# A change to a kernel

A Trainium2 kernel in Tile. Each change is traced through the code before it is run; then its result is given, and at the end why.

## The inputs

The reference program's inputs, by name, type and shape:

~~~text
x: float32 [8, 16, 256, 256]
L0_conv_weights: float32 [3, 3, 16, 8, 16]
L1_conv_base_weight: float32 [16, 16, 9, 9]
L1_conv_spline_weight: float32 [16, 16, 9, 9, 8]
L1_conv_spline_scaler: float32 [16, 16, 9, 9]
L1_conv_bias_weight: float32 [16]
L2_conv_Wq: float32 [256, 256]
L2_conv_bq: float32 [256]
L2_conv_Wk: float32 [256, 256]
L2_conv_bk: float32 [256]
L2_conv_Wv: float32 [256, 256]
L2_conv_bv: float32 [256]
L3_conv_weight: float32 [16, 16, 3, 3]
~~~

## The kernel

This version passes the check below. Parts that the changes do not touch are left out, as marked.

~~~python
import heapq
from contextlib import ExitStack
import numpy as np
import concourse.bass as bass
import concourse.tile as tile
from concourse import mybir
from concourse._compat import with_exitstack
F32 = mybir.dt.float32
AF = mybir.ActivationFunctionType
ALU = mybir.AluOpType
AX = mybir.AxisListType
PSUM = bass.MemoryType.PSUM
DRAM = bass.MemoryType.DRAM
B, C, H, W = 8, 16, 256, 256
P = 128
# ... lines 16 to 20 left out
def _consts():
# ... lines 22 to 24 left out
    unfold = np.zeros((4, 2, C, 2, 2, P), np.float32)
    for h in range(2):
        for k in range(4):
            unfold[k, h, :, h, k % 2] = 0.5 * (np.arange(C)[:, None] == lo[None, :])
    sel = np.stack([16 * g + 8 * h + hi[:, None] == np.arange(32)[None, :] for g in range(2) for h in range(2)], 1)
    spread = np.zeros((4, 2, 2, 8, 2, 2, 8, C), np.float32)
# ... lines 31 to 34 left out
    diff = np.zeros((B, C, C, B), np.float32)
    for i in range(C):
# ... lines 37 to 40 left out
    parts = {
# ... lines 42 to 60 left out
    at = 0
    cols = []
    for name, a in parts.items():
# ... lines 64 to 73 left out
def _ident3():
    a = np.zeros((4, 2, C, 3, 2, C, 2), np.float32)
    for c in range(C):
# ... lines 77 to 82 left out
def _embedding():
    n = 256
    pos = np.arange(C * n, dtype=np.float32)[:, None]
# ... lines 86 to 88 left out
    emb = np.zeros((C * n, n), np.float32)
    emb[:, 0::2] = np.sin(ang)
    emb[:, 1::2] = np.cos(ang)
    emb = emb.reshape(C, 2, P, 2, 8, 16)
    return np.ascontiguousarray(emb.transpose(2, 1, 0, 4, 3, 5)).reshape(P, 2, C, n)
def _layout(w0, bw, sw, sc, bias, wq, bq, wk, bk, wv, bv, w3):
    w0 = w0.reshape(3, 3, C, P)
    wide = np.zeros((2, 2, 4, C, 2, P), np.float32)
# ... lines 97 to 108 left out
    sw = sw.transpose(1, 4, 2, 3, 0).reshape(C, 2, 4, 81 * C).transpose(0, 2, 1, 3).reshape(64, 2 * 81 * C)
    sw = np.concatenate([sw, sw])
    sc = np.broadcast_to(sc.transpose(1, 2, 3, 0).reshape(1, C, 1, 81 * C), (2, C, 4, 81 * C)).reshape(P, 81 * C)
    bt = bw.transpose(1, 2, 3, 0).reshape(C, 9, 3, 3, C)
    main = np.zeros((4, C, 9, 3, 2, C), np.float32)
# ... lines 114 to 122 left out
    l3 = np.zeros((4, 2, C, 3, 2, C, 2), np.float32)
# ... lines 124 to 131 left out
    made = dict(l0=l0, sw=sw, sc=sc, main=main, b1=b1, qk=qk, v=v, bqk=bqk, b2v=b2v, l3=l3)
    return {k: np.ascontiguousarray(a, np.float32) for k, a in made.items()}
class _Buf:
    def __init__(self, kind, make):
        self.kind, self.make, self.tile, self.left = kind, make, None, 0
    def __call__(self):
        if self.tile is None:
            self.tile = self.make()
# ... lines 140 to 154 left out
class _Op:
    __slots__ = ("engine", "us", "run", "lag", "mode", "bufs", "after", "left", "rank")
class _Order:
    def __init__(self, places, period, times):
        self.period, self.times = period, times
        self.free = dict(places)
        self.wrote, self.read = {}, {}
    def op(self, engine, us, run, reads, writes, lag=0.0, mode=None):
        o = _Op()
        o.engine, o.us, o.run, o.lag, o.mode = engine, us, run, lag, mode
        o.after = []
        before = {}
# ... lines 167 to 169 left out
        for k in writes:
            if k in self.wrote:
                before[self.wrote[k]] = 1
            before.update(dict.fromkeys(self.read.get(k, ())))
        before.pop(o, None)
# ... lines 175 to 182 left out
        o.bufs = list(dict.fromkeys(k[0] for k in [*reads, *writes] if isinstance(k[0], _Buf)))
        for b in o.bufs:
            b.left += 1
        return o
    def run(self, sets):
        ready = []
        for n, ops in enumerate(sets):
            for m, o in enumerate(reversed(ops), 1):
# ... lines 191 to 194 left out
        while ready:
            held = []
            while True:
                rank, o = heapq.heappop(ready)
                take = {}
                for b in o.bufs:
# ... lines 201 to 207 left out
            for b in o.bufs:
# ... lines 209 to 212 left out
            for b in o.bufs:
# ... lines 214 to 219 left out
class _Net:
    def __init__(self, ctx, tc, d, out):
        self.tc, self.nc, self.d, self.out = tc, tc.nc, d, out
        self.const = ctx.enter_context(tc.tile_pool(name="const", bufs=1))
        self.dram = ctx.enter_context(tc.tile_pool(name="scratch", bufs=1, space=DRAM))
# ... lines 225 to 229 left out
        self.x1 = self.dram.tile([16, B, C, 10, 2, W], F32, name="x1")
        self.x1p = self.dram.tile([B, 2, C, H // 2 + 1, W], F32, name="x1p")
        self.x2 = [self.dram.tile([C, 8, 16, 16, 2, 16], F32, name=f"x2_{b}") for b in range(B)]
        self.x3 = [self.dram.tile([8, C, 16, 2, WP], F32, name=f"x3_{b}") for b in range(B)]
# ... lines 234 to 236 left out
        at = _CONST[names[0]][0]
# ... lines 238 to 281 left out
    def stats_bc(self, st, less, name, sels=("same_lo",)):
        nc, tc = self.nc, self.tc
        pool = self.const
        with tc.tile_pool(name=f"{name}_ps", bufs=1, space=PSUM) as psum:
            mv = pool.tile([P, 2], F32, name=f"{name}_mv")
            sq = pool.tile([P, 1], F32, name=f"{name}_sq")
            nc.vector.tensor_reduce(mv, st, AX.X, ALU.add)
            nc.vector.tensor_scalar(mv, mv, 1.0 / (H * W), None, ALU.mult)
            nc.vector.tensor_tensor(sq, mv[:, 0:1], mv[:, 0:1], ALU.mult)
            nc.vector.tensor_tensor(mv[:, 1:2], mv[:, 1:2], sq, ALU.subtract)
# ... lines 292 to 294 left out
    def stats0(self):
# ... lines 296 to 298 left out
        with tc.tile_pool(name="s0", bufs=3) as pool, tc.tile_pool(name="s0s", bufs=1) as one:
            st = one.tile([P, n * 8, 6], F32, name="st0")
# ... lines 301 to 305 left out
            with tc.tile_pool(name="g0_ps", bufs=1, space=PSUM) as psum:
                mv = one.tile([P, 2], F32, name="g0_mv")
                nc.vector.bn_aggr(mv, st.rearrange("p n s -> p (n s)"))
                m, r = self.combine(one, psum, self.k["pair"], mv[:, 0:1], mv[:, 1:2], "g0")
# ... lines 310 to 318 left out
    def layer0(self, wd, bd, less0, tiles=range(TILES)):
# ... lines 320 to 322 left out
        with ExitStack() as st:
            one = st.enter_context(tc.tile_pool(name="l0_one", bufs=1))
            self.constants(one, "fold", "ident")
            sbuf = st.enter_context(tc.tile_pool(name="l0_sb", bufs=2))
            psum = st.enter_context(tc.tile_pool(name="l0_ps", bufs=1, space=PSUM))
            w0 = one.tile([P, 6 * P], F32, name="w0")
# ... lines 329 to 331 left out
            tiny = one.tile([P, 1], F32, name="tiny")
# ... lines 333 to 341 left out
            for i in range(2):
                t = one.tile([P, 4, WP], F32, name=f"dn{i}")
                nc.vector.memset(t, 0.0)
                ring.append(t)
            for row in (0, H + 1):
# ... lines 347 to 353 left out
                nc.sync.dma_start(
                    out=self.x1p[:, row and 1, :, row and H // 2, :], in_=ring[0][:, 0, 0:W]
                )
            nc.sync.dma_start(out=self.d0[(H + 2) * ROW :].unsqueeze(0), in_=ring[0][0:1, 0, 0:16])
            places = dict(io=1, kt=2, kr=2, v=6, sq=2, f=2, ls=3, e=2, rs=2, s=3, pr=2, dd=4)
            banks = dict(x=3, u=2)
            order = _Order({**places, **banks}, 48, TIMES)
            def buf(kind, shape, name=None):
                pool = psum if kind in banks else sbuf
                n = {**places, **banks}[kind]
                return _Buf(kind, lambda: pool.tile(shape, F32, name=name or kind, tag=kind, bufs=n))
# ... lines 365 to 388 left out
            def work(i):
# ... lines 390 to 394 left out
                res = buf("io", [P, 2, 512], "res")
                v = [buf("v", [P, 8, 512]) for _ in range(2)]
                def votes(h, j):
# ... lines 398 to 420 left out
                    def rest():
                        for g in range(2):
                            for n in range(2):
                                at = slice(64 * g + 32 * n, 64 * g + 32 * n + 32)
# ... lines 425 to 443 left out
                def votes_wide(h, kt, j, g):
                    ps = buf("x", [P, 2, 512], "cv")
                    def products():
# ... lines 447 to 450 left out
                        for n in range(2):
                            a = 4 * g + 2 * n
                            at = slice(n * 64, n * 64 + 64)
# ... lines 454 to 486 left out
                def squash(s, read):
                    n2 = buf("u", [P, P], "n2")
                    f = buf("f", [P, 4, P])
                    for h in range(2):
                        sq = buf("sq", [P, 512])
                        def square(h=h, sq=sq):
                            nc.scalar.activation(rows(sq()), s(h), AF.Square)
                        def add(h=h, sq=sq):
                            for k in range(4):
                                nc.tensor.matmul(
                                    n2()[32 * k : 32 * k + 32],
                                    fold[:, h, :],
                                    sq()[:, k * P : k * P + P],
# ... lines 500 to 502 left out
                        op("ACT", 0.65, square, read(0) + read(1), [(sq, 0), (f, h)])
                        op("PE", 0.5, add, [(sq, 0)], [(n2, 0)], mode="c32")
# ... lines 505 to 528 left out
                def factor(f, h, also=()):
                    fb = buf("x", [P, 2, 512], "fb")
                    def products():
                        for b in also:
                            b()
                        for n in range(2):
                            for j in range(2):
                                at = slice(64 * j, 64 * j + 64)
# ... lines 537 to 545 left out
                def logits(s, read, f, before):
                    pl = buf("u", [P, 512], "pl")
                    for h in range(2):
# ... lines 549 to 552 left out
                        for g in range(2):
                            n = 4 - g
                            pr = buf("pr", [P, 4, 512])
                            def multiply(h=h, g=g, n=n, p=p, pr=pr):
                                nc.vector.tensor_tensor(
                                    pr()[:, :n].rearrange("p n (r w) -> p n r w", w=W),
                                    v[h]()[:, 4 * g : 4 * g + n].rearrange("p n (r w) -> p n r w", w=W),
                                    p()[:, :, 0:W].unsqueeze(1).to_broadcast([P, n, 2, W]),
# ... lines 561 to 581 left out
                    if before:
                        more = buf("sq", [P, 512])
# ... lines 584 to 594 left out
                def softmax(ls):
# ... lines 596 to 598 left out
                    rs = buf("rs", [P, 512])
# ... lines 600 to 604 left out
                    def less():
                        mx = e()[:, 4, 0:4]
                        nc.vector.tensor_reduce(mx, lg().rearrange("p k a q -> p k q a"), AX.X, ALU.max)
                        nc.vector.tensor_tensor(
                            lg(), lg(), mx.unsqueeze(2).to_broadcast([P, 4, 8, 16]), ALU.subtract
# ... lines 610 to 612 left out
                    def share():
# ... lines 614 to 616 left out
                        nc.vector.tensor_tensor(
                            e()[:, :4], lg(), sm.unsqueeze(2).to_broadcast([P, 4, 8, 16]), ALU.mult
# ... lines 619 to 629 left out
                    op("ACT", 0.6, lambda: nc.scalar.copy(rs(), rt()), [(rt, 0)], [(rs, 0)])
                    return rs
                def weighted(rs):
                    s = buf("s", [P, 2, 2, W])
                    for h in range(2):
                        def term(images, h=h):
                            rb = [buf("x", [P, 2, 512], "rb") if len(a) == 2 else buf("u", [P, 1, 512], "r6") for a in images]
                            def products():
                                for pair, r in zip(images, rb):
                                    for n, a in enumerate(pair):
                                        g, j = a // 4, (0, 2, 1, 3)[a % 4]
                                        at = slice(32 * j, 32 * j + 32)
                                        nc.tensor.matmul(
                                            r()[:, n], spread[at, g, h, :], rs()[at], start=True, stop=True
                                        )
                            op("PE", 1.25, products, [(rs, 0)], [(r, 0) for r in rb] + [(s, "turn")], mode="r32")
                            out = []
                            for pair, r in zip(images, rb):
# ... lines 648 to 682 left out
                    t = weighted(softmax(ls))
                    s, read = (lambda h, t=t: t()[:, :, h]), (lambda h, t=t: [(t, h)])
                    f = squash(s, read)
                def fetch_res():
                    nc.sync.dma_start(
                        out=res().rearrange("p h x -> p (h x)"), in_=xf[:, i * 1024 : i * 1024 + 1024]
                    )
                op("SP", 0.5, fetch_res, [(before, 0)], [(res, 0)], lag=6.0)
                for h in range(2):
                    fb = factor(f, h)
                    def scale(h=h, fb=fb):
                        nc.vector.tensor_tensor(s(h), s(h), fb()[:, :, 0:W], ALU.mult)
                    def add(h=h):
                        nc.gpsimd.tensor_tensor(s(h), s(h), rows(res()[:, h]), ALU.add)
                    op("DVE", 0.72, scale, [(fb, 0)] + read(h), read(h))
                    op("POOL", 1.3, add, [(res, 0)] + read(h), read(h))
                for h in range(2):
                    sq = buf("sq", [P, 512])
                    def measure(h=h, sq=sq):
                        at = slice(2 * i + h, 2 * i + h + 1)
                        x = t()[:, h].rearrange("p r w -> p (r w)")
                        for n, power in enumerate((AF.Identity, AF.Square)):
                            nc.scalar.activation(sq(), x, power, bias=less0, accum_out=stats[:, n, at])
                    op("ACT", 1.4, measure, read(0) + read(1), [(sq, 0)])
                def store():
                    r, n = 4 * i % 8, i // 2
                    def place(n, at):
                        return self.x1[n // 2, :, :, at, n % 2, :].rearrange("b c r w -> (b c) r w")
                    for h in range(2):
                        nc.sync.dma_start(out=place(n, slice(r + 1 + h, r + 5, 2)), in_=t()[:, h])
                        nc.sync.dma_start(
                            out=self.x1p[:, 1 - h, :, 2 * i + h : 2 * i + h + 2].rearrange("b c m w -> b c (m w)"),
                            in_=t()[:, h].rearrange("p r w -> p (r w)"),
                        )
                    if r and n < 31:
                        nc.sync.dma_start(out=place(n + 1, slice(0, 1)), in_=t()[:, 1, 1:2])
                    elif not r and n:
                        nc.sync.dma_start(out=place(n - 1, slice(9, 10)), in_=t()[:, 0, 0:1])
                op("SP", 2.0, store, read(0) + read(1), [], lag=6.0)
                return ops
            first = []
            for i in range(2):
                prepare(i, lambda *a, **k: first.append(order.op(*a, **k)))
            with tc.manual_schedule():
                order.run([first] + [work(i) for i in tiles])
            return stats, less0
    def layer1(self, bc, bc4, images=range(B), strips=range(16)):
        nc, tc = self.nc, self.tc
        with ExitStack() as st:
            one = st.enter_context(tc.tile_pool(name="l1_one", bufs=1))
            tw = one.tile([P, 2, 2, 3, 2, C], F32, name="tw")
            wm = one.tile([P, 3, 2 * C], F32, name="wm")
            sbuf = st.enter_context(tc.tile_pool(name="l1_sb", bufs=1))
            psum = st.enter_context(tc.tile_pool(name="l1_ps", bufs=1, space=PSUM))
            b1 = one.tile([P, 1], F32, name="b1")
            sd = one.tile([P, 8], F32, name="sd")
            nc.vector.tensor_scalar(sd, bc4[:, 1, :], 1.0 / GRID_H, None, ALU.mult)
            bd = one.tile([P, 8], F32, name="bd")
            nc.vector.tensor_tensor(bd, bc4[:, 0, :], sd, ALU.mult)
            nc.vector.tensor_scalar(bd, bd, -1.0, self.k["middle"], ALU.mult, ALU.add)
            xm = one.tile([P, 8], F32, name="xm")
            nc.vector.reciprocal(xm, sd)
            nc.vector.tensor_scalar(xm, xm, self.k["middle"], -1.0, ALU.mult, ALU.mult)
            nc.vector.tensor_tensor(xm, xm, bc4[:, 0, :], ALU.add)
            bz = one.tile([P, 8], F32, name="bz")
            nc.vector.tensor_tensor(bz, bc[:, 0, :], bc[:, 1, :], ALU.mult)
            nc.vector.tensor_scalar(bz, bz, -1.0, None, ALU.mult)
            minus2 = one.tile([P, 1], F32, name="minus2")
            nc.vector.memset(minus2, -2.0)
            pad, keep = self.k["pad"], self.k["keep"]
            lost = one.tile([P, 2, 2], F32, name="lost")
            for end in range(2):
                k = keep[:, 2 + end : 3 + end]
                nc.vector.tensor_scalar(lost[:, end], pad, k, None, ALU.mult)
                nc.vector.tensor_tensor(lost[:, end], pad, lost[:, end], ALU.subtract)
            ring = [one.tile([P, 2, 9, WP], F32, name=f"bases{i}") for i in range(3)]
            sring = []
            for i in range(4):
                s = one.tile([P, 2, WP], F32, name=f"silu{i}")
                nc.gpsimd.memset(s, 0.0)
# ... lines 763 to 769 stand in the diff
            todo = [(b, j) for b in images for j in strips]
            assert len(strips) % 2 == 0
            xrs, raws, ress, parts, to_square = {}, {}, {}, {}, {}
# ... lines 773 to 787 stand in the diff
                for r, to in zip((0, 2), raws[n]):
                    for at, row, k in ((0, r + 4, 4), (64, r, 4)) if n % 2 else ((0, r, 8),):
                        nc.sync.dma_start(
                            out=to[at : at + 16 * k].rearrange("p k w -> p (k w)"),
                            in_=self.x1[j, b, :, row : row + k].rearrange("c r k w -> r c (k w)"),
                        )
            def fetch_res(n):
                b, j = todo[n]
                res = ress[n] = make("res", [P, 2, W])
                nc.sync.dma_start(
# ... lines 798 to 810 stand in the diff
            def clip(n):
                for part in parts[n]:
                    d = part[0]
                    for kind, end in (("a", 2.0), ("e", 1.0)):
                        q = make(kind, [P, 1024])[:, : d.shape[1]]
                        nc.vector.tensor_scalar(q, d, end, end, ALU.min, ALU.subtract)
                        part.append(q)
            def square(n):
                if to_square[n]:
                    part, q, scale = to_square[n].pop(0)
                    sq = make("sq", [P, 1024])[:, : q.shape[1]]
                    nc.scalar.activation(sq, q, AF.Square, scale=scale)
                    part.append(sq)
            def squares(n):
# ... lines 825 to 841 stand in the diff
                    if end is not None:
                        for kind in range(2):
                            row = t[:, kind, p, 1 : 1 + W]
# ... lines 845 to 851 stand in the diff
                    s = sring[n % 2 * 2 + k]
                    nc.scalar.activation(
                        s[:, :, 1 : 1 + W], raw, AF.Silu, bias=bz[:, b : b + 1], scale=bc[:, 1, b : b + 1]
                    )
                    if j == 15 * k:
                        row = s[:, k, 1 : 1 + W]
                        nc.vector.tensor_scalar(row, row, keep[:, k : k + 1], None, ALU.mult)
            def mm(i, n, k, lhs, rhs, start=False, stop=False):
                out = bases_ps[i % 2][32 * n : 32 * n + 32]
                nc.tensor.matmul(
                    out if k is None else out[:, k], lhs, rhs, start=start, stop=stop, skip_group_check=True
                )
            def products(i, kind, q):
                j = todo[i][1]
                cur = ring[i % 3]
                both = cur[:, kind, 0:8].rearrange("p (k m) w -> p k m w", k=2)
                for dx in range(3):
                    lhs = tw[:, kind, q, dx].rearrange("p r o -> p (r o)")
                    cols = slice(dx, dx + W)
                    start = not (q or kind or dx or i % 2)
                    stop = bool(i % 2 and q and kind and dx == 2)
                    for n in range(4):
                        if n + q < 4:
                            mm(i, n, None, lhs, both[:, :, n + q, cols], start, stop)
                        else:
                            mm(i, n, 0, lhs, cur[:, kind, 4, cols], stop=stop)
                            last = cur[:, kind, 8] if j == 15 else ring[(i + 1) % 3][:, kind, 0]
                            mm(i, n, 1, lhs, last[:, cols], stop=stop)
            def silu_products(i):
                for dx in range(3):
                    for n in range(4):
                        for k in (i, i + 1):
                            half = n // 2 ^ k % 2
                            at = slice(64 * half, 64 * half + 64)
                            src = sring[k % 2 * 2 + n % 2]
                            mm(
                                k, n, None, wm[at, dx], src[at, :, dx : dx + W], bool(k % 2 and not dx), dx == 2 and not k % 2
                            )
            def evict(n):
                b, j = todo[n]
                ps, res = bases_ps[n % 2], ress.pop(n)
                y = make("y", [P, 16, 2, 16])
                for k in range(2):
                    nc.vector.scalar_tensor_tensor(
                        y[:, :, k],
                        ps[:, k].rearrange("p (n j) -> p n j", j=16),
                        b1,
                        res[:, k].rearrange("p (n j) -> p n j", j=16),
                        ALU.add,
                        ALU.add,
                    )
                nc.vector.bn_stats(stats[:, b, j, :], y.rearrange("p n k j -> p (n k j)"))
                nc.sync.dma_start(
                    out=self.x2[b][:, :, j].rearrange("c r n k j -> r c (n k j)"),
                    in_=y.rearrange("p n k j -> p (n k j)"),
                )
                if j == 15:
                    nc.vector.bn_aggr(self.mv2[:, :, b], stats[:, b].rearrange("p n s -> p (n s)"))
            def edges(i):
                for kind in range(2):
                    for col in (0, WP - 1):
                        nc.gpsimd.tensor_copy(
                            ring[i][:, kind, :, col : col + 1],
                            pad[:, kind : kind + 1].unsqueeze(1).to_broadcast([P, 9, 1]),
                        )
            N = len(todo)
            with tc.manual_schedule():
                at1, at2 = (ring[i].rearrange("p k m w -> p (k m w)") for i in (1, 2))
                sw, sc, main = at2[:, :2592], at2[:, 2592:3888], at1[:, :864]
                ws = one.tile([P, 2, 3, 3, C], F32, name="ws")
                wf = ws.rearrange("p k h w o -> p (k h w o)")
                fetch_rows(0)
                for name, t in (("sw", sw), ("sc", sc)):
                    nc.sync.dma_start(out=t, in_=self.d[name])
                fetch_raw(0)
                for name, t in (("main", main), ("b1", b1)):
                    nc.sync.dma_start(out=t, in_=self.d[name])
                fetch_rows(1)
                fetch_res(0)
                fetch_raw(1)
                edges(0)
                distances(0)
                clip(0)
                squares(0)
                for k in range(2):
                    part = sw[:, k * 1296 : k * 1296 + 1296]
                    (nc.vector, nc.gpsimd)[k].tensor_tensor(part, part, sc, ALU.mult)
                ps, pm = (t.rearrange("p k w -> p (k w)") for t in bases_ps)
                for k in range(2):
                    for m in range(9):
                        nc.tensor.matmul(
                            ps[:, k * 144 : k * 144 + 144],
                            self.k["ident"],
                            sw[:, k * 1296 + m * 144 : k * 1296 + m * 144 + 144],
                            start=m == 0,
                            stop=m == 8,
                        )
                for m in range(9):
                    nc.tensor.matmul(
# ... lines 951 to 958 stand in the diff
                        nc.vector.tensor_scalar(wf, wf, 1.0 / 6.0, None, ALU.mult)
                        nc.vector.memset(tw, 0.0)
                        for k in range(2):
                            for q in range(2):
                                for h in range(2):
                                    for ro in range(2):
                                        dh = 2 * q + h - ro
                                        if 0 <= dh < 3:
                                            lanes = slice(64 * h, 64 * h + 64)
                                            nc.vector.tensor_copy(tw[lanes, k, q, :, ro, :], ws[lanes, k, dh])
                        nc.vector.tensor_copy(wm.rearrange("p d m -> p (d m)"), pm[:, :96])
                        edges(1)
                        edges(2)
                    if n + 1 < N:
# ... lines 973 to 980 stand in the diff
                        if n + 2 < N:
                            fetch_raw(n + 2)
                        if n + 1 < N:
                            fetch_res(n + 1)
                    steps = self.ahead1(n, N, images, bases_ps)
                    if 1 <= n <= N:
                        for kind, q in ((0, 0), (1, 0), (0, 1), (1, 1)):
                            if (kind, q) == (1, 1) and steps and steps[0][0] == "PE":
                                steps.pop(0)[2]()
                            products(n - 1, kind, q)
                        for step in steps:
                            step[2]()
                        if n % 2:
                            silu_products(n - 1)
                    if n + 1 < N:
                        clip(n + 1)
                        squares(n + 1)
    def ahead1(self, n, N, images, ps):
        if n == 6:
            for name, t in self.w2.items():
                self.nc.sync.dma_start(out=t, in_=self.d[name])
            self.nc.sync.dma_start(out=self.emb0, in_=self.d["emb"][:, :, 0])
        k = n - (N - 13)
        if 0 <= k < 8 and N > 32:
            self.patch(images[0], k % 2, k // 2 * 4, 4)
        if k == 0:
            at = iter([ps[(n + m) % 2].rearrange("p k w -> p (k w)") for m in (0, 1, 4)])
            self.bc2, self.steps = self.stats2_steps(self.small, "g2a", lambda: lambda t=next(at): t)
        slots = ((0, 2), (2, 4), (4, 5), (5, 7), (7, 9))
        return self.steps[slice(*slots[k])] if 0 <= k < len(slots) else []
    def norm_steps(self, pool, name, bank, avg, mean, var):
        nc = self.nc
        n = mean.shape[1]
        m, e, v, r, t = (pool.tile([P, n], F32, name=f"{name}_{k}") for k in "mevrt")
        p, q = bank(), bank()
        def center():
            nc.vector.tensor_copy(m, p()[:, :n])
            nc.vector.tensor_tensor(e, mean, m, ALU.subtract)
            nc.vector.tensor_tensor(e, e, e, ALU.mult)
            nc.vector.tensor_tensor(e, e, var, ALU.add)
        def root():
            nc.scalar.activation(r, v, AF.Ln)
            nc.scalar.activation(r, r, AF.Exp, scale=-0.5)
        def polish():
            nc.vector.tensor_tensor(t, r, r, ALU.mult)
            nc.vector.tensor_tensor(t, t, v, ALU.mult)
            nc.vector.tensor_scalar(t, t, -0.5, 1.5, ALU.mult, ALU.add)
            nc.vector.tensor_tensor(r, r, t, ALU.mult)
        return (m, r), [
            ("PE", 0.6, lambda: nc.tensor.matmul(p()[:, :n], avg, mean, start=True, stop=True), [p]),
            ("DVE", 0.8, center, [p]),
            ("PE", 0.6, lambda: nc.tensor.matmul(q()[:, :n], avg, e, start=True, stop=True), [q]),
            ("DVE", 0.2, lambda: nc.vector.tensor_scalar(v, q()[:, :n], EPS, None, ALU.add), [q]),
            ("ACT", 3.0, root, []),
            ("DVE", 0.8, polish, []),
        ]
    def stats2_steps(self, pool, name, bank):
        nc = self.nc
        mv = self.mv2
        (m, r), steps = self.norm_steps(pool, name, bank, self.k["group"], mv[:, 0], mv[:, 1])
        dg = pool.tile([P, 2, 8, 16], F32, name="g2_dg")
        out = pool.tile([P, 2, 8, 16], F32, name=f"{name}_bc")
        p = bank()
        def turn():
            for i, t in enumerate((m, r)):
                nc.vector.tensor_tensor(
                    dg[:, i],
                    self.k["row0"].unsqueeze(1).to_broadcast([P, 8, 16]),
                    t.unsqueeze(2).to_broadcast([P, 8, 16]),
                    ALU.mult,
                )
        return out, steps + [
            ("DVE", 0.6, turn, []),
            (
                "PE",
                1.2,
                lambda: nc.tensor.matmul(
                    p()[:, :256], self.k["ones"], dg.rearrange("p i b c -> p (i b c)"), start=True, stop=True
                ),
                [p],
# ... lines 1061 to 1063 left out
    def stats3_steps(self, pool, name, bank):
        nc = self.nc
        mv = self.st3[1]
        e, own, dg, out, nm, bias = (
            pool.tile([P, n], F32, name=f"{name}_{k}")
            for k, n in dict(e3=P, own=2, dg=16, bc=16, nm=8, bias=8).items()
# ... lines 1070 to 1077 left out
        def columns():
            for i, a in enumerate((mv[:, 0], e)):
# ... lines 1080 to 1087 left out
        def sums():
            for q in range(4):
                at = slice(32 * q, 32 * q + 32)
# ... lines 1091 to 1113 left out
    def early2(self, pool):
        self.w2 = {
            name: pool.tile(shape, F32, name=f"w2_{name}")
            for name, shape in dict(qk=[P, 2, 512], v=[P, 2, 256], bqk=[P, 512], b2v=[P, 2]).items()
        }
        self.x30 = pool.tile([P, 33 * WP], F32, name="pt0")
        self.pt = [self.x30[:, : C * 512].rearrange("p (h c r f) -> p h c r f", h=2, c=C, r=8)]
# ... lines 1121 to 1137 left out
    def layer2(self, images=range(B), channels=range(C)):
        nc, tc = self.nc, self.tc
        images = list(images)
        with ExitStack() as st:
            self.tpool = st.enter_context(tc.tile_pool(name="l2_t", bufs=2))
            one = st.enter_context(tc.tile_pool(name="l2_one", bufs=1))
            load = st.enter_context(tc.tile_pool(name="l2_load", bufs=2))
            mid = st.enter_context(tc.tile_pool(name="l2_mid", bufs=2))
            wqk, wv, bqk, bv = (self.w2[name] for name in ("qk", "v", "bqk", "b2v"))
            self.pt.append(one.tile([P, 2, C, 8, 32], F32, name="pt1"))
            emb = one.tile([P, 2, C, 256], F32, name="emb")
# ... lines 1149 to 1154 left out
            nc.sync.dma_start(out=emb[:, :, 4:C], in_=self.d["emb"][:, :, 4:C])
            psum = st.enter_context(tc.tile_pool(name="l2_ps", bufs=1, space=PSUM))
            stats = self.st3
            q0, q1, k0, k1 = wqk[:, 0, :256], wqk[:, 1, :256], wqk[:, 0, 256:], wqk[:, 1, 256:]
            wt = one.tile([P, 4, 256], F32, name="wt")
# ... lines 1160 to 1163 left out
            def bank():
                t = []
                def get():
                    if not t:
                        t.append(psum.tile([P, 512], F32, name="pb2", tag="po", bufs=2))
                    return t[0]
                return get
            def patches(b):
                pt = self.pt[b % 2]
                for half in range(2):
                    self.patch(b, half, 0, C)
                return pt
            def rows(b, c):
                res = load.tile([P, 4, 16, 2, 16], F32, name="res2")
                nc.sync.dma_start(
                    out=res.rearrange("p c n k j -> p c (n k j)"),
                    in_=self.x2[b][c : c + 4].rearrange("c r h n k j -> (r h) c (n k j)"),
                )
                return res
            pts, ress = {images[0]: self.pt[images[0] % 2]}, {(images[0], 0): first}
            todo = [(b, c) for b in images for c in channels]
            ts, sums, qks, vts, avs, part = {}, {}, {}, {}, {}, {}
# ... lines 1186 to 1203 left out
            def product(b, c):
                t, d = ts[b, c], sums[b, c]
                ps = part[b, c] = [psum.tile([P, 256], F32, name=f"pq{i}") for i in range(4)]
# ... lines 1207 to 1210 left out
                u = mid.tile([P, 2, 256], F32, name="u2", bufs=1)
                qk = qks[b, c] = mid.tile([P, 2, 512], F32, name="qk", bufs=1)
                both = bqk.rearrange("p (i n) -> p i n", i=2)
                last = qk[:, 1, 256:]
                nc.vector.tensor_tensor(u, ps[0].unsqueeze(1).to_broadcast([P, 2, 256]), both, ALU.add)
                nc.vector.tensor_tensor(u, ps[1].unsqueeze(1).to_broadcast([P, 2, 256]), u, ALU.add)
                nc.vector.tensor_tensor(last, ps[2], u[:, 1], ALU.add)
                nc.vector.tensor_tensor(last, ps[3], last, ALU.add)
                part[b, c].append(u)
            def rest(b, c):
                t, d = ts[b, c], sums.pop((b, c))
                *ps, u = part.pop((b, c))
# ... lines 1223 to 1229 left out
            def values(b, c):
                t = ts[b, c]
                pv = psum.tile([P, 2, 256], F32, name="pv")
                vt = vts[b, c] = mid.tile([P, 2, 2, 8, 2, 8], F32, name="vt")
                for k in range(2):
                    for n in range(2):
                        nc.tensor.matmul(
                            pv[:, k], wv[:, n, k * P : (k + 1) * P], t[:, n, :], start=n == 0, stop=n == 1
                        )
                for k in range(2):
                    src = pv[:, k].rearrange("p (r i o s) -> p o s i r", r=8, i=2, o=2)
                    for o in range(2):
                        nc.scalar.activation(vt[:, k, o], src[:, o], AF.Identity, bias=bv[:, k : k + 1])
            def score(b, c):
                ts.pop((b, c))
                qk = qks.pop((b, c))
# ... lines 1246 to 1255 left out
                a = avs[b, c] = mid.tile([P, 2, 256], F32, name="a", bufs=1)
                nc.scalar.activation(a, ps, AF.Sigmoid, scale=1.0 / 16.0)
            def output(b, c):
                res, vt, a = ress[b, c // 4], vts.pop((b, c)), avs.pop((b, c))
                po = psum.tile([P, 2, 256], F32, name="po", tag="po", bufs=2)
# ... lines 1261 to 1265 left out
                y = mid.tile([P, 2, WP], F32, name="y2", bufs=2)
                inner = y[:, :, 1 : 1 + W]
                nc.vector.tensor_tensor(
                    inner.rearrange("p o (n j) -> p o n j", j=16),
                    po.rearrange("p o (n j) -> p o n j", j=16),
                    res[:, c % 4].rearrange("p n k j -> p k n j"),
                    ALU.add,
                )
                i = b * C + c
# ... lines 1275 to 1281 left out
            def step(steps):
                if steps:
                    steps.pop(0)[2]()
                while steps and steps[0][0] != "PE":
                    steps.pop(0)[2]()
            with tc.manual_schedule():
                prepare(*todo[0])
                for i, (b, c) in enumerate(todo):
# ... lines 1290 to 1303 left out
                    if i + 1 < len(todo):
                        prepare(*todo[i + 1])
                    product(b, c)
                    values(b, c)
                    rest(b, c)
                    if i:
                        output(*todo[i - 1])
# ... lines 1311 to 1313 left out
                output(*todo[-1])
    def first3(self, images, part):
        for b, xs in zip(images, (self.x30, self.x31)):
            self.fetch3([self.nc.sync], b, xs.rearrange("p (g w) -> p g w", w=WP), [part])
        if part == 8:
# ... lines 1319 to 1323 left out
    def fetch3(self, engines, b, xs, part=range(9)):
        rows = self.x3[b].rearrange("r c h k w -> (r c) (h k w)")
        at = xs.rearrange("p g w -> p (g w)")
        n = 4 * WP
        for i in part:
# ... lines 1329 to 1333 left out
    def layer3(self, images=range(B)):
        nc, tc = self.nc, self.tc
        with ExitStack() as st:
            io = st.enter_context(tc.tile_pool(name="l3_io", bufs=2))
            psum = st.enter_context(tc.tile_pool(name="l3_ps", bufs=4, space=PSUM))
            stat = dict.fromkeys(images, self.bc3)
# ... lines 1340 to 1363 left out
            def whole(s, ws, xs, ps):
                for dw in range(3):
                    for j in range(2):
                        for c in range(4):
                            rows = slice(64 * j, 64 * j + 64)
                            product(ps, j, c, rows, ws[0][:, dw], xs, 8 * c + 2 * s, dw, dw == 0, dw == 2)
            def halves(work):
                for dw in range(3):
                    for q, s, ws, xs, ps in work:
                        for j in range(2):
                            k = (2 * j + 1 + q) % 4
                            rows = slice(32 * k, 32 * k + 32)
# ... lines 1376 to 1388 left out
            def store(b, s, y, m=16, at=0, queues=(nc.sync, nc.gpsimd)):
                y = y.rearrange("(c o r) s g j w -> r o c (s g j) w", c=4, r=2)
                def put(c, row, ap, src):
                    to = self.out[b, 0, row % H]
                    queues[c * len(queues) // 4].dma_start(
                        out=bass.AP(tensor=to.tensor, offset=to.offset, ap=[[H * W, C], *ap]), in_=src
# ... lines 1395 to 1417 left out
            seen = io.tile([P, 2], F32, name="seen", bufs=1)
            xs = [t.rearrange("p (g w) -> p g w", w=WP) for t in (self.x30, self.x31)]
            ws = weights(images[0], self.ws3)
            stat[images[-1]], todo = self.stats3_steps(self.small, "g3b", bank)
            with tc.manual_schedule():
                steps = [(n, b, s) for n, b in enumerate(images) for s in range(4)]
                before, parts = None, []
                for n, b, s in steps:
                    if s == 0 and n + 2 < len(images):
                        xs.append(xs[n - 1] if n else io.tile([P, 33, WP], F32, name="x3s", bufs=1))
                        parts += [(n + 2, part) for part in range(9)]
                    if s % 2 == 0:
                        y = io.tile([P, 2, 2, 4, W], F32, name="y3", bufs=4)
                    full, part = (psum.tile([P, 2, 512], F32, name="p3") for _ in range(2))
                    whole(s, ws, xs[n], full)
                    evict(b, s, 0, full, y)
                    now = (b, s, part, y)
                    work = [(0, s, ws, xs[n], part)]
# ... lines 1436 to 1438 left out
                    nc.scalar.copy(seen, part[:, :, 0])
                    if before:
                        done(*before[1])
                    before = (s, ws, xs[n], part), now
                    for m, part in parts[:2]:
                        self.fetch3(loads, images[m], xs[m], [part])
                    del parts[:2]
                    if s % 2:
                        if todo:
                            todo.pop(0)[2]()
                        while todo and todo[0][0] != "PE":
                            todo.pop(0)[2]()
# ... lines 1451 to 1457 left out
def net_kernel(ctx: ExitStack, tc: tile.TileContext, d: dict, out: bass.AP):
    net = _Net(ctx, tc, d, out)
    st = net.layer0(*net.stats0())
    late = ctx.enter_context(tc.tile_pool(name="late", bufs=1))
    net.constants(late, "ident", "ident3")
    net.early2(ctx.enter_context(tc.tile_pool(name="l2_early", bufs=1)))
    net.layer1(*net.stats_bc(*st, "g1", ("same_lo", "same_c4")))
    net.early3(ctx.enter_context(tc.tile_pool(name="l3_early", bufs=1)))
# ... lines 1466 to 1502 left out
def kernel(**inputs):
# ... lines 1504 to 1510 left out
    out = nc.dram_tensor("out_0_dram", (B, C, H, W), F32, kind="ExternalOutput").ap()
# ... lines 1512 to 1515 left out
~~~

## The check

Each version is built for the chip and then run in the instruction-level simulator with its race detector on. The run must end, and the outputs must be finite and agree with the reference within bounds. A version can fail by a data race, a semaphore race, a deadlock, NaN or inf, wrong values, a read of memory that it has not written, or a refusal by the build. The simulator fills memory that was never written with NaN and refuses most reads of bytes that still belong to an earlier tile. Tile gives a tile its slot at its first write; tiles of one tag take their slots in the order in which the code first writes them, while other ready work may be reordered; a deadlock over slots is found when the kernel is built.

## Change 1, to the kernel above

~~~diff
--- before.py
+++ after.py
@@ -763,7 +763,9 @@
                 sring.append(s)
             stats = one.tile([P, 8, 16, 6], F32, name="st2")
             bases_ps = [psum.tile([P, 2, W], F32, name=f"ps1_{i}") for i in range(2)]
-            bufs = dict(xr=3, d=3, a=3, e=3, res=4, rs=4, y=2, sq=3)
+            bufs = dict(xr=3, xt=4, d=3, a=3, e=3, res=3, rs=4, y=2, sq=3)
+            mark = one.tile([P, 1], F32, name="mark")
+            head, tail = slice(0, -1), slice(-1, None)
             def make(kind, shape):
                 return (psum if kind == "sq" else sbuf).tile(shape, F32, name=f"{kind}1", tag=kind, bufs=bufs[kind])
             images, strips = list(images), list(strips)
@@ -773,15 +775,15 @@
             rows = lambda ap: ap.rearrange("p (m w) -> p m w", w=W)
             def fetch_rows(n):
                 b, j = todo[n]
-                pairs = 9 if j == 15 else 8
-                xr = xrs[n] = make("xr", [P, 9 * W])
-                nc.sync.dma_start(
-                    out=xr[:, : pairs * W],
-                    in_=self.x1p[b, :, :, 8 * j : 8 * j + pairs]
-                    .rearrange("h c m w -> (h c) (m w)")
-                    .unsqueeze(1)
-                    .to_broadcast([2 * C, 4, pairs * W]),
-                )
+                xrs[n] = make("xr", [P, 4 * W]), make("xt", [P, 5 * W])
+                for xr, (p, m) in zip(xrs[n], ((0, 4), (4, 5 if j == 15 else 4))):
+                    nc.sync.dma_start(
+                        out=xr[:, : m * W],
+                        in_=self.x1p[b, :, :, 8 * j + p : 8 * j + p + m]
+                        .rearrange("h c m w -> (h c) (m w)")
+                        .unsqueeze(1)
+                        .to_broadcast([2 * C, 4, m * W]),
+                    )
             def fetch_raw(n):
                 b, j = todo[n]
                 raws[n] = [make("rs", [P, 2, W]) for _ in range(2)]
@@ -798,13 +800,13 @@
                     out=res.rearrange("p k w -> p (k w)"), in_=self.x1[j, b, :, 1:9].rearrange("c r k w -> r c (k w)")
                 )
             def groups(n):
-                return [(p, min(4, (9 if todo[n][1] == 15 else 8) - p)) for p in range(0, 9 if todo[n][1] == 15 else 8, 4)]
+                return [(0, 4), (8, 1), (4, 4)] if todo[n][1] == 15 else [(0, 4), (4, 4)]
             def distances(n):
                 b = todo[n][0]
                 parts[n] = []
                 for p, m in groups(n):
                     d = make("d", [P, 1024])[:, : m * W]
-                    xn = xrs[n][:, p * W : (p + m) * W]
+                    xn = xrs[n][p > 0][:, max(p - 4, 0) * W : (max(p - 4, 0) + m) * W]
                     nc.scalar.activation(d, xn, AF.Abs, bias=bd[:, b : b + 1], scale=sd[:, b : b + 1])
                     nc.scalar.activation(d, d, AF.Abs, bias=minus2)
                     parts[n].append([d, xn])
@@ -825,17 +827,21 @@
                 to_square[n] = [(part, q, scale) for part in parts[n] for q, scale in zip(part[2:4], (1.0, 2.0))]
                 for _ in range(bufs["sq"]):
                     square(n)
-            def cubes(n):
-                for (p, m), part in zip(groups(n), parts[n]):
-                    a, e = part[2:4]
-                    for k, q in enumerate((a, e)):
+            def cubes(n, which):
+                for part in parts[n][which]:
+                    for k, q in enumerate(part[2:4]):
                         nc.vector.tensor_tensor(q, q, part[4 + k], ALU.mult)
                         square(n)
+            def values(n, which):
+                for (p, m), part in zip(groups(n)[which], parts[n][which]):
+                    a, e = part[2:4]
                     nc.gpsimd.tensor_tensor(ring[n % 3][:, 0, p : p + m, 1 : 1 + W], rows(e), rows(a), ALU.subtract)
-            def right(n):
+            def after_clip(n):
+                nc.gpsimd.tensor_copy(mark, parts[n][-1 if len(parts[n]) < 3 else 0][3][:, :1])
+            def right(n, which):
                 b, j = todo[n]
                 t = ring[n % 3]
-                for (p, m), part in zip(groups(n), parts.pop(n)):
+                for (p, m), part in zip(groups(n)[which], parts[n][which]):
                     v, r = (t[:, kind, p : p + m, 1 : 1 + W] for kind in range(2))
                     nc.vector.scalar_tensor_tensor(r, rows(part[1]), xm[:, b : b + 1], v, ALU.is_gt, ALU.mult)
                     end = 0 if j == 0 and p == 0 else 1 if p == 8 else None
@@ -845,7 +851,6 @@
                             nc.vector.tensor_scalar(
                                 row, row, keep[:, 2 + end : 3 + end], lost[:, end, kind : kind + 1], ALU.mult, ALU.add
                             )
-                xrs.pop(n)
             def silu(n):
                 b, j = todo[n]
                 for k, raw in enumerate(raws.pop(n)):
@@ -951,8 +956,14 @@
                         pm[:, :96], self.k["ident"], main[:, m * 96 : m * 96 + 96], start=m == 0, stop=m == 8
                     )
                 for n in range(N + 3):
+                    if 1 <= n < N:
+                        after_clip(n)
+                    if 1 <= n <= N:
+                        values(n - 1, tail)
                     if n < N:
-                        cubes(n)
+                        cubes(n, head)
+                        values(n, head)
+                        cubes(n, tail)
                     if n == 0:
                         nc.vector.tensor_copy(wf, ps[:, :288])
                         nc.vector.tensor_tensor(wf[:, 144:], wf[:, 144:], wf[:, :144], ALU.subtract)
@@ -973,8 +984,12 @@
                         distances(n + 1)
                     if 2 <= n < N + 2:
                         evict(n - 2)
+                    if 1 <= n <= N:
+                        right(n - 1, tail)
+                        parts.pop(n - 1)
+                        xrs.pop(n - 1)
                     if n < N:
-                        right(n)
+                        right(n, head)
                         for k in range(2 if n == 0 else n + 3, min(n + 4, N)):
                             fetch_rows(k)
                         silu(n)
~~~

### Trace

1. The hunks, in order.
   - `bufs`: new tag `xt=4`, `res` goes from 4 to 3; new tile `mark` [P,1]; slices `head`, `tail`.
   - `fetch_rows`: one 9-row `xr` tile becomes `xr` (4 rows) and `xt` (5 rows), filled by two DMAs.
   - `groups`/`distances`: for j == 15 the order is (0,4), (8,1), (4,4); `xn` indexes the pair of tiles.
   - `cubes` is split into `cubes` and `values`, each over a slice of parts; `after_clip` is a GpSimd copy into `mark`; `right` takes a slice and no longer pops.
   - Main loop: `after_clip(n)`, `values(n - 1, tail)`, head and tail cubes.
   - Main loop: `right(n - 1, tail)` and the pops, then `right(n, head)`.

2. Fetch bounds. For j=15, `8 * j + p` is 120 with m=4, then 124 with m=5, ending at 129. `x1p` has H // 2 + 1 = 129 rows, so the end is exact. For j=0 the ranges are 0..4 and 4..8. `xt` has 5*W columns and receives m*W of them.
   - Reads: p=0 takes `xrs[n][0]`, columns 0..1024. p=4 takes `xrs[n][1]`, columns 0..1024. p=8 takes `xrs[n][1]`, columns 1024..1280, read only when j=15, when m=5 was loaded. Every byte read has been written.

3. Slots of `xr` (3) and `xt` (4). The prologue fetches 0 and 1; trip 0 fetches 2 and 3 after `right(0, head)`.
   - `xr` of 3 needs `xr` of 0, whose last reader is that `right(0, head)`, already written. `xt` of 3 takes the fourth slot.
   - Trip 1 fetches 4: `xr` of 1 ends at `right(1, head)`, and `xt` of 0 ends at `right(0, tail)`; both precede the fetch. Trip n repeats this with n and n-1.
   - The (8,1) part, also in `xt`, is in head and is read earlier still. Three and four slots are enough.

4. `res` at 3. Trip 0 holds 0 and 1; trip 1 fetches 2. Trip 2 runs `evict(0)`, then `fetch_res(3)`. `evict(n - 2)` always precedes `fetch_res(n + 1)`, so n-1, n and n+1 are live: three.

5. Slots of `a` and `e` (3 each), ordinary strips. `values(n, tail)` now runs in trip n+1, so at `clip(n + 1)` the tail of n still lives, while the head of n ended at `values(n, head)`. Two new tiles plus one live tile make three. This fits without a wait on later code.

6. The same at j=15: can `clip(15)` deadlock? It needs three `a` tiles while the tail of 14 lives: four against three.
   - The VectorE writes part 0 `a`, `e`, then part 1 `a`, `e`, and its write of part 2 `a` must wait for `values(14, tail)`, which the code writes in trip 15.
   - That GpSimd instruction stands behind `after_clip(15)`. With three parts `parts[n][-1 if len(parts[n]) < 3 else 0][3]` picks part 0, whose `e` is already written, so `after_clip` proceeds.
   - `values(14, tail)` then needs `cubes(14, tail)`, earlier on the VectorE in trip 14, and `ring[14 % 3]`, whose previous reader `products(11)` belongs to trip 12. Nothing in its chain needs the blocked clip.
   - The first three squares of strip 15 read part 0 and part 1 `a`, so these three are not held by part 2. One slot rule remains: first writes per tag stay in code order, and here they do. The wait is met by another engine's ready work, so no cycle is formed.
   - Strip 16: live is the tail of 15 only, since both head parts ended at `values(15, head)`. Two new tiles fit. The last strip, 127, repeats 15.

7. With two parts, `after_clip(n)` reads the tail `e` of n, and `clip(n)` for two parts never waits on `values(n - 1, tail)` (step 5). So it cannot wait on what stands behind it.

8. `d` (3) and `sq` (3). `d` of n ends at `clip(n)` in trip n-1, before `distances(n + 1)` in trip n.
   - `squares(n)` makes sq0..2. Head, k=0: the multiply frees sq0, then `square` makes sq3; k=1 uses sq1. Tail uses sq2 and sq3. With three parts, head's four multiplies make sq3, sq4, sq5 as slots free, and tail uses the last two. `part[4 + k]` is present each time, because `to_square` follows part order.

9. Is the ring complete before the matmuls? `products(n - 1)` in trip n reads all rows of `ring[(n - 1) % 3]` and row 0 of `ring[n % 3]`.
   - Rows 4..7 of n-1 come from `values(n - 1, tail)` and `right(n - 1, tail)`, both earlier in trip n. Row 0 of n comes from `values(n, head)` and `right(n, head)`, also earlier. For j=15, row 8 of n-1 is in its head, done one trip before.
   - Trip 128 = N runs `values(127, tail)`, `right(127, tail)`, the pops, then `products(127)`.
   - Trip 0 writes only `ring[0]`, so the weights staged in rings 1 and 2 are consumed before trip 1 writes `ring[1]`, with `edges(1)` between.

10. Write over read: `values(n - 1, tail)` writes rows 4..7 of `ring[(n - 1) % 3]`; `products(n - 2)` read only its row 0. `right` edge rows: p=0 for j=0 and p=8 for j=15 are both in head, and `b`, `j` come from the passed index, so `right(n - 1, tail)` uses the right `xm` column.

11. `after_clip` reads `e` before `cubes(n)` overwrites it in place. The VectorE overwrite is a dependency between engines on a pool tile, ordered by the generated semaphores. `mark` is only written. Successive GpSimd instructions are no barrier between cores, the Trainium skill's GPSIMD page warns; here the generated semaphores order the rewrites of `mark` too. All GpSimd operands are in SBUF, as the skill's PSUM page requires.

12. Names: `parts.pop(n - 1)` follows the last use in `right(n - 1, tail)`; `xrs.pop` likewise.

13. Space per partition: `xr`+`xt` is 12288 + 20480 = 32768, against 27648 before; `res` gives back 2048. Net growth is 3072 bytes plus `mark`. Constants, `early2` and `WP` are partly in left-out lines, so the total cannot be formed; the printed pools leave the budget fairly tight.

14. Weighing: the riskiest access is part 2 of `clip(15)`, which takes a slot freed by an instruction written later; the choice of part 0 in `after_clip` lets that instruction run. The remaining doubts are how the builder treats this forward release under a manual schedule, and the unprinted space total. No printed line shows a fault, so the forecast is that the version runs and agrees.

Verdict before the run: it passes the check (chance of passing: 79 in 100).

### Result

The version passed the check.

## Why change 1 passed

A near version deadlocked:

~~~text
DeadlockException: Deadlock detected!
Tile a1_26822 (needed by I-26823, InstTensorScalarPtr from kernel.py::818) is waiting for a slot of tag 'a' of pool 'l1_sb' (bufs=3); all of that tag's slots are held by a1_26713, a1_26814, a1_26818.
Tile sq1_26835 (needed by I-26836, InstActivation from kernel.py::824) is waiting for a slot of tag 'sq' of pool 'l1_ps' (bufs=3); all of that tag's slots are held by sq1_26826, sq1_26828, sq1_26830.
If the tiles on a line above must be live at the same time, raise bufs= for their tag or give some of them another tag.
  line 1527, in kernel: with tile.TileContext(nc) as tc:
~~~

From that version to this one:

~~~diff
--- before.py
+++ after.py
@@ -766,5 +766,5 @@
             bufs = dict(xr=3, xt=4, d=3, a=3, e=3, res=3, rs=4, y=2, sq=3)
             mark = one.tile([P, 1], F32, name="mark")
-            head, tail = slice(0, 1), slice(1, None)
+            head, tail = slice(0, -1), slice(-1, None)
             def make(kind, shape):
                 return (psum if kind == "sq" else sbuf).tile(shape, F32, name=f"{kind}1", tag=kind, bufs=bufs[kind])
@@ -801,5 +801,5 @@
                 )
             def groups(n):
-                return [(p, min(4, (9 if todo[n][1] == 15 else 8) - p)) for p in range(0, 9 if todo[n][1] == 15 else 8, 4)]
+                return [(0, 4), (8, 1), (4, 4)] if todo[n][1] == 15 else [(0, 4), (4, 4)]
             def distances(n):
                 b = todo[n][0]
@@ -838,5 +838,5 @@
                     nc.gpsimd.tensor_tensor(ring[n % 3][:, 0, p : p + m, 1 : 1 + W], rows(e), rows(a), ALU.subtract)
             def after_clip(n):
-                nc.gpsimd.tensor_copy(mark, parts[n][-1][3][:, :1])
+                nc.gpsimd.tensor_copy(mark, parts[n][-1 if len(parts[n]) < 3 else 0][3][:, :1])
             def right(n, which):
                 b, j = todo[n]
~~~

The riskiest place is `clip(15)`. Tag `a` has three slots. Strip 15 has three parts, and the tail `a` of strip 14 is still live because `values(n - 1, tail)` now runs in the next trip. The third `a` must therefore wait for an instruction written later, which stands behind `after_clip(15)` on GpSimd.

In the near version `after_clip` read `parts[n][-1][3]`, the `e` of that same third part. VectorE could write that `e` only after the blocked `a`, so the wait closed on itself. The message fits: a1_26822 waits, held by one old tile, a1_26713, and two recent ones, a1_26814 and a1_26818. That these are strip 14's tail and parts 0 and 1 of strip 15 is likely from the numbering. The sq1_26835 line is likely a consequence: its slot needs a VectorE multiply queued behind the blocked clip.

Choosing index 0 for three parts makes `after_clip(15)` read an `e` already written, so the release runs.

`slice(0, -1)` protects strip 16. Strip 15's tail is now one part, so one live `a` plus two new ones fill three slots; the old split left two live, needing four (that case alone not run). The rule is from the code's order and counts, and the message.

On a chip. No chip run of this version is shown, and a pass in the simulator leaves that open.

The trace in hindsight. The forecast was right, and step 6 decided it: part 2's slot wait, and part 0 in `after_clip`; it also closed strip 16.

Step 6 is false in "whose previous reader `products(11)` belongs to trip 12". `products(13)`, in trip 14, reads row 0 of `ring[14 % 3]` through `ring[(i + 1) % 3][:, kind, 0]`, as step 10 says. `products(11)` is the last reader of rows 4 to 7 only; the conclusion stands, since trip 14 issues `products(13)` before `clip(15)`.

Step 9 is false in "Trip 0 writes only `ring[0]`": trip 0 also runs `edges(1)` and `edges(2)`, after the staged weights are used. Its "reads all rows of `ring[(n - 1) % 3]` and row 0 of `ring[n % 3]`" is too wide: `products` reads row 8 of its own ring only at j == 15, and row 0 of the next ring only at the other strips; the check covers both cases.

The result settles step 14's two doubts, the forward release and the space total of step 13, which rested on left-out lines.

To carry over. When a tile's last use moves into the next trip, count the tag's live tiles at the strip with the most parts and at the strip after it. If a first write must wait for a release written later, check that nothing ahead of that release on its engine needs a result queued behind the blocked write.
